# A change to a kernel

A Trainium2 kernel in raw Bass. Each change is traced through the code before it is run; then its result is given, and at the end why.

## The inputs

From the reference program:

~~~python
kernel_name = 'mk_lm_tower_d1_tok_ids1024_r4_fa41df'
~~~

The reference program's inputs, by name, type and shape:

~~~text
x: int32 [16, 256]
L0_tok_emb: float32 [8000, 256]
L0_tok_w_q: float32 [256, 256]
L0_tok_w_k: float32 [256, 256]
L0_tok_w_v: float32 [256, 256]
L0_tok_pos_enc: float32 [512, 256]
L0_attn_ln_w: float32 [256]
L0_attn_ln_b: float32 [256]
L0_attn_in_proj_w: float32 [1288, 256]
L0_attn_conv_w: float32 [768, 4]
L0_attn_conv_b: float32 [768]
L0_attn_dt_bias: float32 [8]
L0_attn_A_log: float32 [8]
L0_attn_D: float32 [8]
L0_attn_norm_w: float32 [512]
L0_attn_out_proj_w: float32 [256, 512]
L0_ffn_w_router: float32 [256, 8]
L0_ffn_w1: float32 [8, 256, 1024]
L0_ffn_w2: float32 [8, 1024, 256]
L0_ffn_bias: float32 [1, 1, 256]
~~~

## The kernel

This version passes the check below. Parts that the changes do not touch are left out, as marked.

~~~python
import concourse.bass as bass
from concourse import mybir
from contextlib import ExitStack
F32 = mybir.dt.float32
F32R = mybir.dt.float32r
BF16 = mybir.dt.bfloat16
I32 = mybir.dt.int32
U32 = mybir.dt.uint32
ALU = mybir.AluOpType
ACT = mybir.ActivationFunctionType
AX = mybir.AxisListType
P = 128
# ... lines 13 to 20 left out
    def __init__(self, sem, steps=1, credit=0):
        self.sem, self.steps, self.credit = sem, steps, credit
    def __getitem__(self, p):
        return self.sem
    def now(self, r, p, step=None):
        step = self.steps if step is None else step
        return r.value(2 * self.steps, self.credit - 2 * self.steps + p * self.steps + step)
    def before(self, r, p):
        assert self.credit == 2 * self.steps
        return r.value(2 * self.steps, (p - 1) * self.steps)
# ... lines 31 to 35 left out
    def now(self, r, p):
        return r.value(self.per_turn, self.credit)
    def before(self, r, p):
        assert self.credit == self.per_turn
        return r.value(self.per_turn, 0)
class Chain:
    def __init__(self, eng, sem, links, r=None, p=0, times=2):
        self.eng, self.sem, self.links, self.count = eng, sem, links, 0
        self.r, self.p, self.times = r, p, times
    def mark(self, ins):
        self.count += 1
        ins.then_inc(self.sem, 1)
        return self.count
    def wait(self, count=None):
        self.eng.wait_ge(self.sem, self.value(self.count if count is None else count))
# ... lines 51 to 69 left out
def lm_block(nc, tokens, emb, w_qT, w_kT, w_v, pos_encT, ln_w, ln_b, in_wT, conv_w, conv_b, dt_bias, A_log,
             D_skip, norm_w, out_wT, w_router, w1, w2, bias, out, slots_dram):
    N_TILES = tokens.shape[1]
    T = N_TILES * P
    VOCAB, DM = emb.shape
    KD = DM // P
    L = 2 * P
    NB = T // L
    PAIRS = NB // 2
    DI = out_wT.shape[0]
    NH = dt_bias.shape[1]
    HD = DI // NH
    KI = DI // P
    NS = P
    CC = DI + 2 * NS
    MC = CC // P
    TAPS = conv_w.shape[2]
    NE = w_router.shape[2]
    FF = w1.shape[1]
    KF = FF // P
    CAP = 2 * T // NE
    NSLOT = NE * CAP
    JS = CAP // P
    GW = 4 * P
    NG = CAP // GW
# ... lines 95 to 101 stand in the diff
        def sem(name):
            return ctx.enter_context(nc.semaphore(name))
# ... lines 104 to 106 left out
            return DmaSignal([sem(f"{name}{p}") for p in range(2)], per_turn, credit)
# ... lines 108 to 113 stand in the diff
        staged = w_raw[:, :, :].rearrange("p w n -> p (w n)")
        w_in = staged[:, 0:W_IN].rearrange("p (k n) -> p k n", k=KD)
        wqk_in = staged[:, W_IN:W_IN + 2 * KD * DM].rearrange("p (s k n) -> p s k n", s=2, k=KD)
# ... lines 117 to 129 left out
        w_in_hi = fb("w_in_hi", [P, KD, in_wT.shape[1]], F32R)
        w_in_lo = fb("w_in_lo", [P, KD, in_wT.shape[1]], F32R)
        w_dt = fb("w_dt", [P, KD, NH])
        w_out = fb("w_out", [P, KI, DM])
# ... lines 134 to 144 left out
        bias_b = fb("bias_b", [P, DM])
# ... lines 146 to 160 left out
        hT = [t[:, :, :] for t in hn]
# ... lines 162 to 164 left out
        xc = pair("xc", [P, MC, L])
        sz = pair("sz", [P, KD, DI])
        xs = pair("xs", [P, KD, DI])
        xdt = pair("xdt", [P, KD, DI])
        seg_hi, seg = shared(("seg_hi", [P, KD, NH, P], F32R), ("seg", [P, KD, NH, P]))
        seg_lo, y, yT = shared(("seg_lo", [P, KD, NH, P], F32R), ("y", [P, KD, DI]), ("yT", [P, KD, KI, P]))
# ... lines 171 to 174 left out
        h2 = pair("h2", [P, KD, DM])
        hb = pair("hb", [P, KD, DM])
        rows = pair("rows", [P, KD, ROW])
        v2T = pair("v2T", [P, KD, L])
# ... lines 179 to 184 left out
        dt_ = pair("dt_", [P, KD, NH]); a_ = pair("a_", [P, KD, NH])
        a_hi = pair("a_hi", [P, KD, NH], F32R); a_lo = pair("a_lo", [P, KD, NH], F32R)
        ea = pair("ea", [P, NH]); edec = pair("edec", [P, NH])
        ss = pair("ss", [P, KD]); msq = pair("msq", [P, KD]); rms = pair("rms", [P, KD])
# ... lines 189 to 198 left out
        eb = lambda name, shape, dt=F32: sb(name, shape, dt, second)
        w_hi = [eb(f"w_hi{q}", [P, 2, KD * FF], F32R) for q in range(2)]
        w_lo = [eb(f"w_lo{q}", [P, 2, KD * FF], F32R) for q in range(2)]
        xe = [eb(f"xe{q}", [P, JS, ROW]) for q in range(2)]
        xe_hi = [eb(f"xe_hi{g}", [P, KD, GW], F32R) for g in range(2)]
        xe_lo = [eb(f"xe_lo{g}", [P, KD, GW], F32R) for g in range(2)]
# ... lines 205 to 208 left out
        base = eb("base", [P, JS, DM])
        e_now = eb("e_now", [P, 1])
        is_first = [eb(f"is_first{q}", [P, JS]) for q in range(2)]
# ... lines 212 to 217 stand in the diff
        s_qk = sem("s_qk")
        s_early = sem("s_early")
        s_small = sem("s_small")
        s_win = [sem(f"s_win{k}") for k in range(KD)]
# ... lines 222 to 228 stand in the diff
        s_below = sem("s_below")
# ... lines 230 to 236 left out
        s_dump = sem("s_dump")
# ... lines 238 to 252 left out
        xs_psum = signal("xs_psum", 2); xs_ready = signal("xs_ready", 2); xdt_ready = signal("xdt_ready", 2)
# ... lines 254 to 258 left out
        y_ready = signal("y_ready", 2); ss_ready = signal("ss_ready")
# ... lines 260 to 264 left out
        hb_stored = dma_signal("hb_stored", 16, 16)
# ... lines 266 to 276 left out
        w1_split = sem("w1_split")
# ... lines 278 to 283 stand in the diff
        xe_split = sem("xe_split")
# ... lines 285 to 290 left out
        added = sem("added")
# ... lines 292 to 300 left out
        def bc(ap, shape):
            return ap.to_broadcast(shape)
        GROUPS = (2, 0, 1)
# ... lines 304 to 312 stand in the diff
        y_bank = bank[1][2:4]
        block = ctx.enter_context(nc.Block(no_gpsimd_drain=True))
        @block.sync
        def _(sp):
            sp.dma_start(tok_all[:, 0:N_TILES], tokens).then_inc(s_tok, 16)
            sp.dma_start(wqk_in[:, 0, :, :], w_qT.rearrange("(k p) n -> p k n", p=P)).then_inc(s_qk, 16)
            sp.dma_start(wqk_in[:, 1, :, :], w_kT.rearrange("(k p) n -> p k n", p=P)).then_inc(s_qk, 16)
            sp.dma_start(posT[:, :, :], pos_encT).then_inc(s_early, 16)
            sp.dma_start(wv[:, :, :], w_v.rearrange("(k p) n -> p k n", p=P)).then_inc(s_early, 16)
            sp.wait_ge(gathered[0], gathered.per_turn)
# ... lines 323 to 331 left out
            for dst, src in small:
                sp.dma_start(dst, src).then_inc(s_small, 16)
            sp.wait_ge(s_template, 1)
            for loaded in s_win:
                sp.wait_ge(loaded, 16)
# ... lines 337 to 345 stand in the diff
                         w1[0:DM, :].rearrange("(k p) f -> p k f", p=P)).then_inc(w_loaded, 16)
            sp.dma_start(w_raw[:, 1, :].rearrange("p (k f) -> p k f", k=KF),
                         w2[0:FF, :].rearrange("(k p) f -> p k f", p=P)).then_inc(w_loaded, 16)
            with sp.Fori(1, PAIRS + 1) as reg:
                r = Turn(reg)
                for p in range(2):
                    sp.wait_ge(hb_ready[p], hb_ready.now(r, p))
                    sp.dma_start(out[bass.ds(r.value(2 * L, p * L - 2 * L), L), :]
                                 .rearrange("(k p) n -> p k n", p=P), hb[p][:, :, :]).then_inc(hb_stored[p], 16)
# ... lines 355 to 378 left out
            with sp.Fori(1, NE // 2) as r:
                for q in range(2):
# ... lines 381 to 383 left out
                    sp.wait_ge(slot_info, e)
                    load_slots(e + 1, q)
            load_weights(NE - 1)
            sp.wait_ge(added, 16 * NE * JS)
            sp.wait_ge(expert_added, 2 + NE)
        @block.gpsimd
        def _(pool):
            g = nc.gpsimd
            g.memset(zero_row[:, :], 0.0)
# ... lines 393 to 398 stand in the diff
            pool.wait_ge(s_mask0, 1)
            g.affine_select(out=ident[:, :], in_=ident[:, :], compare_op=ALU.not_equal, fill=1.0, base=0,
                            pattern=[[-1, P]], channel_multiplier=1)
            g.affine_select(out=tri[:, :], in_=tri[:, :], compare_op=ALU.is_ge, fill=0.0, base=0,
                            pattern=[[1, P]], channel_multiplier=-1)
            g.affine_select(out=below[:, :], in_=below[:, :], compare_op=ALU.is_gt, fill=0.0, base=0,
# ... lines 405 to 410 stand in the diff
            g.iota(zero_row[:, C_TOK:C_TOK + 1].bitcast(I32), pattern=[[0, 1]], base=T,
                   channel_multiplier=1).then_inc(s_template, 1)
# ... lines 413 to 425 left out
            for p in range(2):
                pool.sem_inc(hb_stored[p], hb_stored.credit)
# ... lines 428 to 430 left out
            for k in range(KD):
# ... lines 432 to 440 stand in the diff
                g.tensor_tensor(w_out[:, :, :], w_out[:, :, :], bc(nw[:, :].unsqueeze(2), [P, KI, DM]), ALU.mult)\
# ... lines 442 to 481 left out
            def with_bias(r, p):
                pool.wait_ge(hb_stored[p], hb_stored.before(r, p))
                pool.wait_ge(h2_ready[p], h2_ready.now(r, p))
                g.tensor_tensor(hb[p][:, :, :], h2[p][:, :, :], bc(bias_b[:, :].unsqueeze(1), [P, KD, DM]),
                                ALU.add).then_inc(hb_ready[p], 1)
            def describe_rows(t, p):
                hold(pool, tok_next[p], tok_next.now(t, p, 0))
                hold(pool, ohs_ready[p], ohs_ready.now(t, p))
                g.tensor_copy(rows[p][:, :, C_TOK].bitcast(I32), tok_iota[:, :])
                g.tensor_copy(rows[p][:, :, C_E0], topf[p][:, :, 0])
                g.tensor_tensor(rows[p][:, :, C_W0:C_W0 + 2], top[p][:, :, 0:2],
                                bc(linv[p][:, :].unsqueeze(2), [P, KD, 2]), ALU.mult).then_inc(row_info[p], 1)
                g.tensor_tensor(tok_iota[:, :], tok_iota[:, :], tok_step[:, :], ALU.add).then_inc(tok_next[p], 1)
# ... lines 495 to 504 left out
            def free_rows(t, p):
                pool.wait_ge(scattered[p], scattered.now(t, p))
                pool.sem_inc(rows_free[p], 1)
            def half(p, f, b, t, nf, final=False):
                q = 1 - p
                if not f:
                    if b:
# ... lines 512 to 514 left out
                        pool.wait_ge(y_ready[q], y_ready.now(b, q))
                        with_bias(Turn(b.reg, b.shift - 1), q)
# ... lines 517 to 533 stand in the diff
                if not final:
# ... lines 535 to 570 left out
            def fetch_sums():
                for j in range(JS):
                    g.indirect_dma_start(base[:, j, :], None, out,
                                         bass.IndirectOffsetOnAxis(ap=tok_slot[1][:, j:j + 1], axis=0))\
                        .then_inc(fetched[j * 2 // JS], 16)
                for part in fetched:
                    pool.wait_ge(part, 16 * (JS // 2))
            def write_sums():
                pool.wait_ge(summed_up, 1)
                for j in range(JS):
                    if j >= JS // 2:
# ... lines 582 to 588 stand in the diff
                if last:
                    pool.wait_ge(slot_info, NE)
# ... lines 591 to 596 left out
        def _(act):
            sc = nc.scalar
# ... lines 599 to 601 left out
            def copy(dst, src, signal_, func=ACT.Copy, **kw):
                sc.activation(dst, src, func, **kw).then_inc(signal_, 1)
# ... lines 604 to 671 left out
            def decay(r, p, i):
                act.wait_ge(seg_psum[p], seg_psum.now(r, p, i + 1))
                c, half_ = i // 2, i % 2
                copy(seg[p][:, c, 4 * half_:4 * half_ + 4, :].rearrange("p h l -> p (h l)"),
                     bank[p][SEG_BANK[i]][:, :], decay_ready[p], ACT.Exp)
# ... lines 677 to 693 stand in the diff
            def transposed_rows(t, p):
                act.wait_ge(v2T_psum[p], v2T_psum.now(t, p))
                copy(flat(v2T[p][:, :, :]), bank[p][2][:, :], v2T_ready[p])
# ... lines 697 to 699 left out
            def half(p, f, b, t, nf, final=False):
                q = 1 - p
                if b and not f:
# ... lines 703 to 708 left out
                    x_rows(b, q, 0)
# ... lines 710 to 723 stand in the diff
                    return
# ... lines 725 to 772 left out
                    last_tap(f, p, 2)
# ... lines 774 to 779 stand in the diff
                if m == 0:
                    act.wait_ge(w_loaded, n * 32)
                    act.wait_ge(y_psum, n * JS)
# ... lines 783 to 785 left out
            def experts(r, last):
                for g in range(2 * NG):
# ... lines 788 to 797 left out
                    if last and g == 2 * NG - 2:
                        for j in (2, 3):
                            act.wait_ge(ye_ready, 2 + JS * (NE - 1) + j)
                            act.wait_ge(y_psum, Y0 + JS * (NE - 1) + j + 1)
                            sc.activation(ye[1][:, j, :], y_bank[j % 2][:, 0:DM], ACT.Copy,
# ... lines 803 to 808 stand in the diff
            vc = nc.vector
            def flat(t):
                return t.rearrange("p a b -> p (a b)")
            def heads(t):
                return t.rearrange("p (h d) -> p h d", h=NH)
# ... lines 814 to 816 left out
            prep.wait()
# ... lines 818 to 825 left out
            def embedded(r, p):
                dve.wait_ge(xT_psum[p], xT_psum.now(r, p))
                vc.scalar_tensor_tensor(out=flat(xT[p][:, :, :]), in0=bank[p][3][:, :], scalar=float(DM) ** 0.5,
# ... lines 829 to 837 stand in the diff
                routing = Chain(dve, routing_chain, ROUTING_LINKS, t, p)
                def norm_stats(ch, p, src, st6, mean_var):
                    for c in range(KD):
                        last = ch.mark(vc.bn_stats(st6[:, c, :], src[:, c, :]))
                    hold(dve, ch.sem, ch.value(last))
                    for c in range(KD):
                        last = ch.mark(vc.bn_aggr(mean_var[:, c, :], st6[:, c, :]))
                    ch.wait()
# ... lines 846 to 927 left out
                def segment_inputs(r, p, part, a_part):
# ... lines 929 to 932 left out
                    if part is seg_lo:
                        ins.then_inc(seg_in[p], 1)
                def mask_scores(r, p, where):
# ... lines 936 to 941 stand in the diff
                                     bc(dt_[p][:, c, :].unsqueeze(2), [P, NH, HD]), ALU.mult).then_inc(xdt_ready[p], 1)
                def decay_scores(r, p, c):
                    dve.wait_ge(decay_ready[p], decay_ready.now(r, p, 2 * c + 2))
                    dve.wait_ge(edec_ready[p], edec_ready.now(r, p))
                    dve.wait_ge(gm_ready[p], gm_ready.now(r, p))
                    vc.tensor_tensor(seg[p][:, c, :, :], seg[p][:, c, :, :], bc(gm[p][:, c, :].unsqueeze(1), [P, NH, P]),
                                     ALU.mult).then_inc(m_ready[c][p], 1)
# ... lines 949 to 961 left out
                def second_y(r, p):
                    back.wait(carried_y.last)
                    dve.wait_ge(skip_ready[p], skip_ready.now(r, p, 2))
                    back.mark(vc.tensor_tensor(y[p][:, 1, :], y[p][:, 1, :], xs[p][:, 1, :], ALU.add))
                    back.wait()
                    dve.wait_ge(yd_psum[p], yd_psum.now(r, p))
                    own = back.mark(vc.tensor_tensor(y[p][:, 1, :], bank[p][YD_BANK[1]][:, :], y[p][:, 1, :], ALU.add))
                    gated(r, p, 1, own)
                def mean_square(r, p):
# ... lines 971 to 982 stand in the diff
                def residual_norm(r, p):
                    own = Chain(dve, residual_chain, RESIDUAL_LINKS, r, p)
                    hold(dve, h2_ready[p], h2_ready.now(r, p))
                    norm_stats(own, p, h2[p], stats2[p], mv2[p])
# ... lines 987 to 994 stand in the diff
                    logits = bank[p][3][:, 0:KD * NE].rearrange("p (c e) -> p c e", c=KD)
                    routing.mark(vc.tensor_reduce(lmax[p][:, :], logits, AX.X, ALU.max, negate=True))
                    routing.wait()
# ... lines 998 to 1018 left out
                def slots_of(t, p):
# ... lines 1020 to 1027 left out
                    routing.wait(summed)
# ... lines 1029 to 1031 left out
                    routing.wait(kept)
                    placed = routing.mark(vc.scalar_tensor_tensor(out=sl[p][:, :], in0=sl[p][:, :],
                                                                  scalar=-float(NSLOT), in1=valid[p][:, :],
# ... lines 1035 to 1040 stand in the diff
                        routing.wait()
                q = 1 - p
                if b and not f:
                    mask_scores(b, q, p)
# ... lines 1045 to 1060 stand in the diff
                    count_choices(p)
                    back.close()
# ... lines 1063 to 1075 left out
                if f and not b:
                    dve.wait_ge(s_small, 16 * N_SMALL)
                    dve.wait_ge(s_nega, 1)
                    prep.mark(vc.tensor_scalar(neg_a[:, :], neg_a[:, :], -1.0, None, ALU.mult))
                    prep.wait()
                if t:
# ... lines 1082 to 1091 stand in the diff
                    split_hT(f, p)
                if b:
                    second_y(b, q)
                if f:
# ... lines 1096 to 1101 stand in the diff
                    conv(f, p, 0)
                if t:
# ... lines 1104 to 1106 left out
                if b:
                    mean_square(b, q)
# ... lines 1109 to 1115 stand in the diff
                    back.close()
                if t:
# ... lines 1118 to 1120 left out
            dve.sem_inc(xe_split, 1)
# ... lines 1122 to 1134 left out
            def experts(r, last):
                def slot_infos(e, q):
                    ch = Chain(dve, moe_chain_sem, MOE_LINKS, e, q)
# ... lines 1138 to 1142 left out
                    ch.wait()
                    ch.mark(vc.tensor_tensor(wd[q][:, :], wd[q][:, :], is_first[q][:, :], ALU.mult))
# ... lines 1145 to 1151 stand in the diff
                def split_x(g):
                    dve.wait_ge(xeT_psum, r * (2 * NG) + (g + 1 - 2 * NG))
                    for k in range(KD):
                        vc.tensor_copy(xe_hi[g % 2][:, k, :], x_bank[k][:, :]).then_inc(x_half, 1)
                    for k in range(KD):
                        dve.wait_ge(x_half, r * (2 * NG * KD) + (g * KD + k + 1 - 2 * NG * KD))
                        ins = vc.tensor_tensor(xe_lo[g % 2][:, k, :], x_bank[k][:, :], xe_hi[g % 2][:, k, :].bitcast(F32),
                                               ALU.subtract)
                    ins.then_inc(xe_split, 1)
# ... lines 1161 to 1166 left out
                def weigh(g):
                    q, half = g // NG, g % NG
                    for n in range(2 if last and g == 2 * NG - 2 else 4):
# ... lines 1170 to 1172 left out
                        if last and g == 2 * NG - 1 and n == 0:
                            dve.wait_ge(fetched[1], 16 * (JS // 2))
                        dve.wait_ge(y_psum, r * (2 * JS) + (Y0 + 4 * g + n + 1 - 2 * JS))
# ... lines 1176 to 1179 left out
                        else:
                            ins = vc.tensor_scalar(ye[q][:, j, :], y_bank[n % 2][:, 0:DM], w_slot[q][:, j:j + 1], None,
# ... lines 1182 to 1188 stand in the diff
                for g in range(2 * NG):
# ... lines 1190 to 1193 left out
                    if last and g == 2 * NG - 2:
                        dve.wait_ge(fetched[0], 16 * (JS // 2))
                        dve.wait_ge(ye_ready, 2 + JS * (NE - 1) + JS // 2)
# ... lines 1197 to 1205 left out
        def _(pe):
            te = nc.tensor
            def keep_clock(spare, times):
                for _ in range(times):
                    te.matmul(bank[spare][1][:, 0:P], ident[:, :], ident[:, :], start=True, stop=True)
# ... lines 1211 to 1218 left out
            def transposes(p, b, srcs):
                for n, src in enumerate(srcs):
                    ins = te.transpose(bank[p][b][:, n * P:(n + 1) * P], src, ident[:, :])
                return ins
# ... lines 1223 to 1226 left out
            def half(p, f, b, t, nf, final=False):
# ... lines 1228 to 1247 left out
                def attend(r, p):
# ... lines 1249 to 1259 left out
                def project(p, dst, transposed, k, tokens_, columns, first_, last_):
# ... lines 1261 to 1263 left out
                    for n, (h_, w_) in enumerate(pairs_):
                        ins = te.matmul(dst, *((w_, h_) if transposed else (h_, w_)), start=first_ and n == 0,
# ... lines 1266 to 1273 stand in the diff
                            ins = te.matmul(bank[p][1][:, c * NH:(c + 1) * NH], hT[p][:, k, c * P:(c + 1) * P],
# ... lines 1275 to 1308 left out
                def segment_sums(r, p, i):
# ... lines 1310 to 1317 left out
                    if i == 3:
                        pe.wait_ge(xs_ready[p], xs_ready.now(r, p, 1))
                        pe.wait_ge(xdt_ready[p], xdt_ready.now(r, p, 1))
                    for part in (seg_hi, seg_lo):
                        ins = te.matmul(bank[p][SEG_BANK[i]][:, :], below_r[:, :],
# ... lines 1323 to 1335 stand in the diff
                    pe.wait_ge(bs_ready[p], bs_ready.now(r, p))
                    pe.wait_ge(xdec_ready[p], xdec_ready.now(r, p))
                    te.matmul(bank[p][3][:, :], bs[p][:, :], xdec[p][:, :], start=True, stop=True)\
                        .then_inc(state_psum[p], 1)
# ... lines 1340 to 1346 stand in the diff
                                        xdt[p][:, c, h * HD:(h + 1) * HD], start=True, stop=True)
                    ins.then_inc(yd_psum[p], 1)
# ... lines 1349 to 1353 left out
                def to_yT(r, p, c):
# ... lines 1355 to 1372 stand in the diff
                        pe.wait_ge(v_ready[p], v_ready.now(f, p))
                    transposes(p, 2, [rows[p][:, c, k * P:(k + 1) * P] for k in range(KD) for c in range(KD)])\
                        .then_inc(v2T_psum[p], 1)
                def route(t, p):
# ... lines 1377 to 1382 left out
                def choices_before(t, p):
                    pe.wait_ge(ohs_ready[p], ohs_ready.now(t, p))
                    for c in range(KD):
                        dst = bank[p][3][:, CHOICES + c * NE:CHOICES + (c + 1) * NE]
                        te.matmul(dst, before_b[:, :], ohs[p][:, c, :], start=True, stop=False)
                        for cc in range(c):
                            te.matmul(dst, ones_b[:, :], ohs[p][:, cc, :], start=False, stop=False)
                        ins = te.matmul(dst, ones_b[:, :], oh_sum[:, :], start=False, stop=True)
                    ins.then_inc(pos_psum[p], 1)
                q = 1 - p
                if b and not f:
                    project_z(b, q, 0)
                    project_z(b, q, 1)
# ... lines 1396 to 1406 stand in the diff
                    chunk_state(b, q)
                    own_chunk(b, q, 0)
# ... lines 1409 to 1426 stand in the diff
                    choices_before(t, p)
# ... lines 1428 to 1462 left out
                if not b:
                    keep_clock(q, FILL["hT"])
                if f:
# ... lines 1466 to 1475 stand in the diff
                if f:
# ... lines 1477 to 1503 left out
            def experts(r, last):
# ... lines 1505 to 1526 left out
                def second_product(g):
                    q = g // NG
                    pe.wait_ge(w2_split, r * 2 + (q - 1))
                    for j in range(4):
                        pe.wait_ge(ye_ready, r * (2 * JS) + (4 * g + j + 1 - 2 * JS))
# ... lines 1532 to 1538 left out
                        ins.then_inc(y_psum, 1)
# ... lines 1540 to 1552 stand in the diff
                    first_product(g)
# ... lines 1554 to 1558 left out
def kernel(x, L0_tok_emb, L0_tok_w_q, L0_tok_w_k, L0_tok_w_v, L0_tok_pos_enc, L0_attn_ln_w, L0_attn_ln_b,
# ... lines 1560 to 1564 left out
    A = np.asarray
    x = A(x)
    nb, length = x.shape
    tokens = nb * length
    dm = A(L0_tok_emb).shape[1]
    ne, _, ff = A(L0_ffn_w1).shape
# ... lines 1571 to 1589 left out
    arrays, aps = {}, {}
# ... lines 1591 to 1597 stand in the diff
    return r.results[0]["out"][:tokens].reshape(nb, length, dm)
~~~

## The check

Each version is built for the chip and then run in the instruction-level simulator with its race detector on. The run must end, and the outputs must be finite and agree with the reference within bounds. A version can fail by a data race, a semaphore race, a deadlock, NaN or inf, wrong values, a read of memory that it has not written, or a refusal by the build. The simulator fills memory that was never written with NaN and refuses most reads of bytes that still belong to an earlier tile.

## Change 1, to the kernel above

~~~diff
--- before.py
+++ after.py
@@ -95,7 +95,7 @@
     ROW = slots_dram.shape[1]
     C_W0, C_E0, C_TOK = DM, DM + 2, DM + 3
     assert (L, KD, MC, NS, TAPS) == (256, 2, 6, 128, 4) and NH * P == 1024 and NE == 8 and HD * NH == 4 * P
-    FRONT_LINKS, BACK_LINKS, RESIDUAL_LINKS, ROUTING_LINKS, MOE_LINKS, N_EARLY, N_SMALL = 29, 4, 4, 14, 3, 2, 10
+    FRONT_LINKS, BACK_LINKS, RESIDUAL_LINKS, ROUTING_LINKS, MOE_LINKS, N_EARLY, N_SMALL = 29, 4, 4, 14, 4, 2, 10
     with ExitStack() as ctx:
         def sb(name, shape, dt=F32, c=ctx):
             return c.enter_context(nc.sbuf_tensor(name, shape, dt))
@@ -108,6 +108,8 @@
         ident = sb("ident", [P, P])
         w_raw = sb("w_raw", [P, 2, KD * FF])
         zero_row = sb("zero_row", [P, ROW])
+        warm = sb("warm", [P, 1])
+        spare_row = sb("spare_row", [P, JS])
         tok_iota = sb("tok_iota", [P, KD], I32)
         tok_step = sb("tok_step", [P, KD], I32)
         W_IN = KD * in_wT.shape[1]
@@ -212,6 +214,7 @@
         wd = [eb(f"wd{q}", [P, JS]) for q in range(2)]
         w_slot = [eb(f"w_slot{q}", [P, JS]) for q in range(2)]
         tok_slot = [eb(f"tok_slot{q}", [P, JS], I32) for q in range(2)]
+        unfilled = [eb(f"unfilled{q}", [P, JS]) for q in range(2)]
         second.close()
         bank = [[ctx.enter_context(nc.psum_tensor(f"bank{p}{i}", [P, 512], F32)) for i in range(4)]
                 for p in range(2)]
@@ -222,7 +225,6 @@
         s_wout = sem("s_wout")
         w_out_ready = sem("w_out_ready")
         w_in_split = sem("w_in_split")
-        w_in_low0 = sem("w_in_low0")
         s_tok = sem("s_tok")
         hold.counts = {nc.vector.engine: sem("dve_held"), nc.gpsimd.engine: sem("pool_held")}
         s_clamped = sem("s_clamped")
@@ -278,6 +280,8 @@
         w2_split = sem("w2_split")
         xe_loaded = [dma_signal(f"xe{half_}_loaded", 16) for half_ in range(NG)]
         first_rows = sem("first_rows")
+        first_half = sem("first_half")
+        first_high = sem("first_high")
         slot_info = sem("slot_info")
         xeT_psum = sem("xeT_psum")
         x_half = sem("x_half")
@@ -304,9 +308,9 @@
         XBC_BANK, Z_BANK, SEG_BANK = (2, 0, 3), (2, 0), (1, 3, 0, 2)
         CHOICES = KD * NE
         XS_BANK, YD_BANK, YT_BANK = (2, 1), (1, 0), (3, 1)
-        FILL = dict(t=4, scores=4, attend=7, hT=30, dt=12)
-        DRAIN = dict(rows=2, seg0=2, rows1=8, state=6, yT1=5, out=4)
-        LAST = dict(v2T=19, route=2, choices=8)
+        FILL = dict(t=4, scores=4, attend=5, hT=18, dt=8)
+        DRAIN = dict(rows=2, seg0=1, seg2=8, state=2, out=2)
+        LAST = dict(v2T=10, route=2, choices=9)
         PER_TURN = 2 * NG * KF
         h_bank = bank[0]
         x_bank = bank[1][0:2]
@@ -337,9 +341,9 @@
             sp.wait_ge(s_wout, 16)
             sp.dma_start(slots_dram.rearrange("(n p) c -> p n c", p=P),
                          zero_row[:, :].unsqueeze(1).to_broadcast([P, NSLOT // P, ROW])).then_inc(s_fill, 16)
-            sp.dma_start(out[T:T + P, :], zero_row[:, 0:DM]).then_inc(s_dump, 16)
-            sp.wait_ge(w_in_split, KD + 1)
-            sp.wait_ge(w_in_low0, 1)
+            sp.dma_start(out[T:T + CAP, :].rearrange("(j p) n -> p j n", p=P),
+                         zero_row[:, 0:DM].unsqueeze(1).to_broadcast([P, JS, DM])).then_inc(s_dump, 16)
+            sp.wait_ge(w_in_split, 2 * KD)
             sp.wait_ge(w_out_ready, 1)
             sp.wait_ge(s_wqk, 1)
             sp.dma_start(w_raw[:, 0, :].rearrange("p (k f) -> p k f", k=KD),
@@ -393,6 +397,7 @@
             for m, val in ((ident, 0.0), (tri, 1.0), (below, 1.0), (before_b, 1.0), (ones_b, 1.0)):
                 g.memset(m[:, :], val)
             g.memset(neg_half[:, :], -0.5)
+            g.memset(warm[:, :], 0.0)
             g.memset(tok_step[:, :], L)
             g.memset(oh_sum[:, :], 0.0)
             g.memset(tok_all[:, N_TILES:], 0).then_inc(s_mask0, 1)
@@ -405,6 +410,8 @@
                             pattern=[[-1, P]], channel_multiplier=1)
             g.affine_select(out=before_b[:, :], in_=before_b[:, :], compare_op=ALU.is_gt, fill=0.0, base=0,
                             pattern=[[1, P]], channel_multiplier=-1)
+            g.iota(spare_row[:, :], pattern=[[P, JS]], base=0, channel_multiplier=0,
+                   allow_small_or_imprecise_dtypes=True)
             g.iota(e_iota[:, :], pattern=[[1, NE]], base=0, channel_multiplier=0,
                    allow_small_or_imprecise_dtypes=True)
             g.iota(tok_iota[:, :], pattern=[[P, KD]], base=0, channel_multiplier=1).then_inc(s_masks, 1)
@@ -432,9 +439,11 @@
                 pool.wait_ge(s_win[k], 16)
                 g.tensor_copy(w_in_hi[:, k, :], w_in[:, k, :]).then_inc(w_in_split, 1)
             g.tensor_copy(w_dt[:, :, :], w_in[:, :, DI + CC:])
-            pool.wait_ge(w_in_split, KD)
-            g.tensor_tensor(w_in_lo[:, 1, :], w_in[:, 1, :], w_in_hi[:, 1, :].bitcast(F32), ALU.subtract)\
-                .then_inc(w_in_split, 1)
+            def low_half(k):
+                pool.wait_ge(w_in_split, KD + k)
+                g.tensor_tensor(w_in_lo[:, k, :], w_in[:, k, :], w_in_hi[:, k, :].bitcast(F32), ALU.subtract)\
+                    .then_inc(w_in_split, 1)
+            low_half(0)
             def scale_w_out():
                 pool.wait_ge(s_wout, 16)
                 pool.wait_ge(s_small, 16 * N_SMALL)
@@ -517,17 +526,15 @@
                         second_root(t, p)
                         gated_root(b, q)
                         with_bias(t, p)
-                        describe_rows(t, p)
                         second_root(b, q)
-                        with_bias(b, q)
-                    else:
-                        describe_rows(t, p)
+                    describe_rows(t, p)
                     scatter_rows(t, p)
-                    free_rows(t, p)
                     return
                 if b:
                     decayed_x(b, q)
                 norm_roots(f, p)
+                if not b:
+                    low_half(1)
                 if b:
                     skip_x(b, q, 0)
                     skip_x(b, q, 1)
@@ -582,7 +589,7 @@
                         hold(pool, ye_ready, 2 + JS * (NE - 1) + j + 1)
                     g.indirect_dma_start(out, bass.IndirectOffsetOnAxis(ap=tok_slot[1][:, j:j + 1], axis=0),
                                          ye[1][:, j, :], None).then_inc(added, 16)
-                    pool.wait_ge(added, 16 * (JS * (NE - 1) + j + 1))
+                pool.wait_ge(added, 16 * JS * NE)
                 pool.sem_inc(expert_added, 1)
             def experts(r, last):
                 add_results(r * 2 - 1, 0)
@@ -677,17 +684,24 @@
             def end_decay(r, p):
                 act.wait_ge(decay_ready[p], decay_ready.now(r, p, 2))
                 copy(edec[p][:, :], seg[p][:, 0, :, P - 1], edec_ready[p])
+            def late_rows(r, p):
+                act.wait_ge(xdt_ready[p], xdt_ready.now(r, p))
+                copy(xs[p][:, 1, :], bank[1 - p][2][:, :], xs_ready[p])
             def x_rows(r, p, c):
                 act.wait_ge(xs_psum[p], xs_psum.now(r, p, c + 1))
                 copy(xs[p][:, c, :], bank[p][XS_BANK[c]][:, :], xs_ready[p])
             def state(r, p):
                 act.wait_ge(state_psum[p], state_psum.now(r, p))
                 copy(st[p][:, :], bank[p][3][:, :], st_ready[p])
+            def square(r, p, c):
+                act.wait_ge(y_ready[p], y_ready.now(r, p, c + 1))
+                ins = sc.activation(sz[p][:, c, :], y[p][:, c, :], ACT.Square, accum_out=ss[p][:, c:c + 1])
+                if c == KD - 1:
+                    ins.then_inc(ss_ready[p], 1)
             def squares(r, p):
                 act.wait_ge(y_ready[p], y_ready.now(r, p))
                 for c in range(KD):
-                    ins = sc.activation(sz[p][:, c, :], y[p][:, c, :], ACT.Square, accum_out=ss[p][:, c:c + 1])
-                ins.then_inc(ss_ready[p], 1)
+                    square(r, p, c)
             def transposed_y(r, p, c):
                 act.wait_ge(yT_psum[p], yT_psum.now(r, p, c + 1))
                 copy(flat(yT[p][:, c, :, :]), bank[p][YT_BANK[c]][:, :], yT_ready[p])
@@ -710,14 +724,15 @@
                     decay(b, q, 0)
                     decay(b, q, 1)
                     end_decay(b, q)
-                    x_rows(b, q, 1)
                     carry_exp(b, q)
                     decay(b, q, 2)
                     decay(b, q, 3)
+                    late_rows(b, q)
                     state(b, q)
+                    square(b, q, 0)
                     transposed_y(b, q, 0)
+                    square(b, q, 1)
                     transposed_y(b, q, 1)
-                    squares(b, q)
                     norm_2(t, p)
                     transposed_rows(t, p)
                     router_exp(t, p)
@@ -774,6 +789,7 @@
                 if b:
                     squares(b, q)
             run_batches(sc.Fori, half, PAIRS)
+            sc.activation(warm[:, :], warm[:, :], ACT.Gelu_apprx_tanh)
             act.wait_ge(part_done, 1)
             act.sem_inc(hhi_ready, H_BANKS)
             def high_weights(n, q, m):
@@ -803,6 +819,8 @@
                                           scale=w_slot[1][:, j:j + 1]).then_inc(ye_ready, 1)
             for m in range(CHUNKS):
                 high_weights(1, 0, m)
+            act.wait_ge(xeT_psum, 1)
+            sc.activation(xe_hi[0][:, 1, :], x_bank[1][:, :], ACT.Copy).then_inc(first_high, 1)
             run_experts(sc.Fori, experts)
         @block.vector
         def _(dve):
@@ -829,9 +847,6 @@
                                         in1=flat(posT[:, :, :]), op0=ALU.mult, op1=ALU.add).then_inc(xT_ready[p], 1)
             dve.wait_ge(s_early, 16 * N_EARLY)
             embedded(Turn(1), 0)
-            dve.wait_ge(w_in_split, 1)
-            vc.tensor_tensor(w_in_lo[:, 0, :], w_in[:, 0, :], w_in_hi[:, 0, :].bitcast(F32), ALU.subtract)\
-                .then_inc(w_in_low0, 1)
             def half(p, f, b, t, nf, final=False):
                 front = Chain(dve, front_chain, FRONT_LINKS, f, p)
                 back = Chain(dve, back_chain, BACK_LINKS, b, 1 - p)
@@ -936,6 +951,10 @@
                     dve.wait_ge(bs_ready[p], bs_ready.now(r, p))
                     vc.tensor_tensor(gm[p][:, :, :], bank[where][3][:, P:3 * P].rearrange("p (c l) -> p c l", c=KD),
                                      bc(tri[:, :].unsqueeze(1), [P, KD, P]), ALU.mult).then_inc(gm_ready[p], 1)
+                def times_dt_early(r, p):
+                    dve.wait_ge(xs_psum[p], xs_psum.now(r, p))
+                    vc.tensor_tensor(heads(xdt[p][:, 1, :]), heads(bank[1 - p][2][:, :]),
+                                     bc(dt_[p][:, 1, :].unsqueeze(2), [P, NH, HD]), ALU.mult).then_inc(xdt_ready[p], 1)
                 def times_dt(r, p, c):
                     dve.wait_ge(xs_ready[p], xs_ready.now(r, p, c + 1))
                     vc.tensor_tensor(heads(xdt[p][:, c, :]), heads(bank[p][XS_BANK[c]][:, :]),
@@ -971,12 +990,12 @@
                     dve.wait_ge(ss_ready[p], ss_ready.now(r, p))
                     vc.tensor_scalar(msq[p][:, :], ss[p][:, :], 1.0 / DI, EPS, ALU.mult, ALU.add)\
                         .then_inc(msq_ready[p], 1)
-                def residual_sum(r, p):
+                def residual_sum(r, p, where):
                     dve.wait_ge(out_psum[p], out_psum.now(r, p))
                     dve.wait_ge(rms_ready[p], rms_ready.now(r, p))
                     dve.wait_ge(hu_ready[p], hu_ready.now(r, p))
                     for c in range(KD):
-                        ins = vc.scalar_tensor_tensor(out=h2[p][:, c, :], in0=bank[p][0][:, c * DM:(c + 1) * DM],
+                        ins = vc.scalar_tensor_tensor(out=h2[p][:, c, :], in0=bank[where][0][:, c * DM:(c + 1) * DM],
                                                       scalar=rms[p][:, c:c + 1], in1=hu[p][:, c, :],
                                                       op0=ALU.mult, op1=ALU.add)
                     ins.then_inc(h2_ready[p], 1)
@@ -987,8 +1006,8 @@
                     vc.tensor_scalar(lm2[p][:, :], mv2[p][:, :, 0], -1.0, None, ALU.mult)
                     vc.tensor_scalar(lv2[p][:, :], mv2[p][:, :, 1], EPS, None, ALU.add).then_inc(lv2_ready[p], 1)
                     own.close()
-                def residual(r, p):
-                    residual_sum(r, p)
+                def residual(r, p, where):
+                    residual_sum(r, p, where)
                     residual_norm(r, p)
                 def router_in(t, p):
                     dve.wait_ge(logit_psum[p], logit_psum.now(t, p))
@@ -1035,6 +1054,10 @@
                                                                   op0=ALU.add, op1=ALU.mult))
                     routing.wait(placed)
                     vc.tensor_scalar(slot[p][:, :], sl[p][:, :], float(NSLOT), None, ALU.add).then_inc(slot_ready[p], 1)
+                def with_bias(r, p):
+                    dve.wait_ge(hb_stored[p], hb_stored.before(r, p))
+                    vc.tensor_tensor(hb[p][:, :, :], h2[p][:, :, :], bc(bias_b[:, :].unsqueeze(1), [P, KD, DM]),
+                                     ALU.add).then_inc(hb_ready[p], 1)
                 def count_choices(p):
                     for c in range(KD):
                         routing.mark(vc.tensor_tensor(oh_sum[:, :], oh_sum[:, :], ohs[p][:, c, :], ALU.add))
@@ -1045,16 +1068,16 @@
                     segment_inputs(b, q, seg_hi, a_hi)
                     times_dt(b, q, 0)
                     segment_inputs(b, q, seg_lo, a_lo)
+                    times_dt_early(b, q)
                     decay_scores(b, q, 0)
-                    times_dt(b, q, 1)
                     decay_scores(b, q, 1)
-                    residual_sum(t, p)
+                    residual_sum(t, p, p)
                     first_y(b, q)
                     carried_y(b, q)
                     second_y(b, q)
                     residual_norm(t, p)
                     mean_square(b, q)
-                    residual(b, q)
+                    residual(b, q, p)
                     router_in(t, p)
                     router_top(t, p)
                     slots_of(t, p)
@@ -1082,10 +1105,11 @@
                     router_in(t, p)
                 if b:
                     times_dt(b, q, 1)
+                if b:
+                    decay_scores(b, q, 1)
                 if t:
                     router_top(t, p)
                 if b:
-                    decay_scores(b, q, 1)
                     first_y(b, q)
                     carried_y(b, q)
                 if f:
@@ -1096,6 +1120,8 @@
                     dt_in(f, p)
                 if t:
                     slots_of(t, p)
+                if not f:
+                    with_bias(t, p)
                 if nf:
                     embedded(nf, q)
                 if f:
@@ -1109,7 +1135,7 @@
                 if f:
                     conv(f, p, 2)
                 if b and nf:
-                    residual(b, q)
+                    residual(b, q, q)
                 if f:
                     front.close()
                 if b:
@@ -1145,7 +1171,11 @@
                     ch.wait()
                     vc.tensor_tensor(w_slot[q][:, :], wd[q][:, :], xe[q][:, :, C_W0 + 1], ALU.add)
                     vc.tensor_scalar(e_now[:, :], e_now[:, :], 1.0, None, ALU.add)
-                    ch.mark(vc.tensor_copy(tok_slot[q][:, :], xe[q][:, :, C_TOK].bitcast(I32)))
+                    ch.mark(vc.scalar_tensor_tensor(out=unfilled[q][:, :], in0=xe[q][:, :, C_TOK].bitcast(I32),
+                                                    scalar=float(T), in1=spare_row[:, :], op0=ALU.is_ge, op1=ALU.mult))
+                    ch.wait()
+                    ch.mark(vc.tensor_tensor(tok_slot[q][:, :], xe[q][:, :, C_TOK].bitcast(I32), unfilled[q][:, :],
+                                             ALU.add))
                     hold(dve, ch.sem, ch.value(ch.count))
                     dve.sem_inc(slot_info, 1)
                     ch.close()
@@ -1182,7 +1212,14 @@
                                                    ALU.mult)
                         ins.then_inc(ye_ready, 1)
                 if last is None:
-                    split_x(0)
+                    dve.wait_ge(first_half, 1)
+                    vc.tensor_copy(xe_hi[0][:, 0, :], x_bank[0][:, :]).then_inc(x_half, 1)
+                    dve.wait_ge(x_half, 1)
+                    vc.tensor_tensor(xe_lo[0][:, 0, :], x_bank[0][:, :], xe_hi[0][:, 0, :].bitcast(F32), ALU.subtract)\
+                        .then_inc(x_half, 1)
+                    dve.wait_ge(first_high, 1)
+                    vc.tensor_tensor(xe_lo[0][:, 1, :], x_bank[1][:, :], xe_hi[0][:, 1, :].bitcast(F32), ALU.subtract)\
+                        .then_inc(xe_split, 1)
                     slot_infos(Turn(1), 0)
                     low_weights(1, 0, 1, w2_split)
                     return
@@ -1266,8 +1303,7 @@
                                         stop=last_ and n == 2)
                     return ins
                 def project_dt(r, p):
-                    pe.wait_ge(w_in_split, KD + 1)
-                    pe.wait_ge(w_in_low0, 1)
+                    pe.wait_ge(w_in_split, 2 * KD)
                     pe.wait_ge(hT_ready[p], hT_ready.now(r, p))
                     for c in range(KD):
                         for k in range(KD):
@@ -1323,13 +1359,13 @@
                                         part[p][:, c, 4 * half:4 * half + 4, :].rearrange("p h l -> p (h l)"),
                                         start=part is seg_hi, stop=part is seg_lo)
                     ins.then_inc(seg_psum[p], 1)
-                def x_to_rows(r, p, c):
+                def x_to_rows(r, p, c, where=None):
                     if c == 0:
                         pe.wait_ge(sz_ready[p], sz_ready.now(r, p, 1))
                         pe.wait_ge(xc_ready[p], xc_ready.now(r, p))
-                    else:
+                    elif where is None:
                         pe.wait_ge(decay_ready[p], decay_ready.now(r, p, 1))
-                    transposes(p, XS_BANK[c], [xc[p][:, m, c * P:(c + 1) * P] for m in range(KI)])\
+                    transposes(p if where is None else where, XS_BANK[c] if where is None else 2, [xc[p][:, m, c * P:(c + 1) * P] for m in range(KI)])\
                         .then_inc(xs_psum[p], 1)
                 def chunk_state(r, p):
                     pe.wait_ge(decay_ready[p], decay_ready.now(r, p, 2))
@@ -1340,7 +1376,8 @@
                 def own_chunk(r, p, c):
                     pe.wait_ge(m_ready[c][p], m_ready[c].now(r, p))
                     if c == 0:
-                        pe.wait_ge(xs_ready[p], xs_ready.now(r, p, 2))
+                        if f:
+                            pe.wait_ge(xs_ready[p], xs_ready.now(r, p, 2))
                         pe.wait_ge(xdt_ready[p], xdt_ready.now(r, p, 2))
                     for h in range(NH):
                         ins = te.matmul(bank[p][YD_BANK[c]][:, h * HD:(h + 1) * HD], seg[p][:, c, h, :],
@@ -1355,18 +1392,18 @@
                     pe.wait_ge(y_ready[p], y_ready.now(r, p, c + 1))
                     transposes(p, YT_BANK[c], [y[p][:, c, k * P:(k + 1) * P] for k in range(KI)])\
                         .then_inc(yT_psum[p], 1)
-                def project_rows(r, p, c):
+                def project_rows(r, p, c, where):
                     pe.wait_ge(w_out_ready, 1)
                     pe.wait_ge(yT_ready[p], yT_ready.now(r, p, c + 1))
                     for k in range(KI):
-                        ins = te.matmul(bank[p][0][:, c * DM:(c + 1) * DM], yT[p][:, c, k, :], w_out[:, k, :],
+                        ins = te.matmul(bank[where][0][:, c * DM:(c + 1) * DM], yT[p][:, c, k, :], w_out[:, k, :],
                                         start=(k == 0), stop=(k == KI - 1))
                     if c == KD - 1:
                         ins.then_inc(out_psum[p], 1)
                 def project_out(r, p):
                     pe.wait_ge(yT_ready[p], yT_ready.now(r, p))
                     for c in range(KD):
-                        project_rows(r, p, c)
+                        project_rows(r, p, c, p)
                 def to_v2T(t, p):
                     pe.wait_ge(v2_ready[p], v2_ready.now(t, p))
                     if f:
@@ -1396,11 +1433,11 @@
                     state_inputs(b, q, p)
                     keep_clock(p, DRAIN["rows"])
                     x_to_rows(b, q, 0)
+                    x_to_rows(b, q, 1, p)
                     keep_clock(p, DRAIN["seg0"])
                     segment_sums(b, q, 0)
                     segment_sums(b, q, 1)
-                    keep_clock(p, DRAIN["rows1"])
-                    x_to_rows(b, q, 1)
+                    keep_clock(p, DRAIN["seg2"])
                     segment_sums(b, q, 2)
                     segment_sums(b, q, 3)
                     keep_clock(p, DRAIN["state"])
@@ -1409,18 +1446,18 @@
                     from_state(b, q)
                     own_chunk(b, q, 1)
                     to_yT(b, q, 0)
-                    pe.wait_ge(y_ready[q], y_ready.now(b, q))
-                    project_rows(b, q, 0)
+                    pe.wait_ge(h2_ready[p], h2_ready.now(t, p))
+                    project_rows(b, q, 0, p)
                     to_yT(b, q, 1)
                     keep_clock(p, DRAIN["out"])
-                    project_rows(b, q, 1)
+                    project_rows(b, q, 1, p)
                     to_v2T(t, p)
                     route(t, p)
-                    choices_before(t, p)
                     return
                 if not f:
                     keep_clock(p, LAST["v2T"])
                     to_v2T(t, p)
+                    choices_before(t, q)
                     keep_clock(p, LAST["route"])
                     route(t, p)
                     keep_clock(p, LAST["choices"])
@@ -1466,10 +1503,11 @@
                     to_hT(f, p)
                 if b:
                     from_state(b, q)
+                if b:
+                    own_chunk(b, q, 1)
                 if t:
                     choices_before(t, p)
                 if b:
-                    own_chunk(b, q, 1)
                     to_yT(b, q, 0)
                 if not b:
                     keep_clock(q, FILL["dt"])
@@ -1540,13 +1578,13 @@
                 if last is None:
                     pe.wait_ge(xe_split, 1)
                     pe.wait_ge(first_rows, 16)
-                    for j in range(4):
-                        if j == 2:
-                            pe.wait_ge(xe_loaded[0][0], 16)
-                        for k in range(KD):
+                    for k, signal_ in ((0, first_half), (1, xeT_psum)):
+                        for j in range(4):
+                            if k == 0 and j == 2:
+                                pe.wait_ge(xe_loaded[0][0], 16)
                             ins = te.transpose(x_bank[k][:, j * P:(j + 1) * P], xe[0][:, j, k * P:(k + 1) * P],
                                                ident[:, :])
-                    ins.then_inc(xeT_psum, 1)
+                        ins.then_inc(signal_, 1)
                     keep_clock(0, 6)
                     return
                 for g in range(2 * NG):
@@ -1591,7 +1629,7 @@
     for name, a in laid_out.items():
         arrays[name] = np.ascontiguousarray(a)
         aps[name] = nc.dram_tensor(name, a.shape, mybir.dt.from_np(a.dtype), kind="ExternalInput").ap()
-    aps["out"] = nc.dram_tensor("out", (tokens + P, dm), F32, kind="ExternalOutput").ap()
+    aps["out"] = nc.dram_tensor("out", (tokens + 2 * tokens // ne, dm), F32, kind="ExternalOutput").ap()
     aps["slots_dram"] = nc.dram_tensor("slots_dram", (2 * tokens, dm + 4), F32).ap()
     lm_block(nc, **aps)
     r = run_bass_kernel_spmd(nc, [arrays], core_ids=[0])
~~~

### Trace

1. The diff in order.
- `MOE_LINKS` 3→4; permanent SBUF `warm` [P,1] and `spare_row` [P,JS]; `unfilled{q}` in the second region.
- Semaphore `w_in_low0` goes; `first_half` and `first_high` come.
- Filler counts in `FILL`, `DRAIN`, `LAST`.
- SP: zero rows `out[T:T+CAP]`; waits on `w_in_split` at `2 * KD`.
- Pool: `warm` memset, `spare_row` iota, `low_half(k)`, drain order, `free_rows` and `with_bias(b, q)` removed, one `added` wait after the scatters.
- ACT: `late_rows`, `square` per chunk, a Gelu warm-up, `xe_hi[0][:, 1]`.
- DVE: `times_dt_early`, `where` for the residual, `with_bias`, earlier `decay_scores(b, q, 1)`, `unfilled`, a split first expert.
- PE: x rows of chunk 1 into `bank[p][2]`, output projection into `bank[p][0]`, moved `choices_before`, transposes by k.
- Host: `out` has T + 2T/NE rows.

2. `w_in_split`: two increments come from the high copies. `low_half(0)` waits 2 and makes 3; `low_half(1)` waits 3 and makes 4 = `2 * KD`. SP and `project_dt` wait 4. `low_half(1)` sits under `if not b` past the `not f` return, so it runs only in the first half, once.
Can it starve? It follows `norm_roots(f, p)`, which feeds hT, and `project_dt` itself waits `hT_ready`; the norm precedes the use of `w_in_lo`. SP stalls a little longer before its w_raw loads, but its small loads were issued earlier. `w_dt`'s read of the staging stands ahead of both low halves on Pool. No cycle shows.

3. Spare rows: the template gives T+p. `unfilled` is (tok >= T)·128j, so `tok_slot` becomes T+p+128j, at most T+CAP-1 for j = JS-1. `out` holds T+CAP rows on the host side, and SP zeroes the CAP spare ones. Filled tokens are below T and get 0. An expert sees a token once, so the JS scatters in `write_sums` name different rows if a slot's partition matches its template row; the load layout of `xe` is left out. Their overlap without intermediate waits is therefore harmless, and the wait for `16 * JS * NE` still demands every completion. The Trainium skill's DMA page warns that unordered DMAs may land in any order; distinct rows need none.

4. Chain in `slot_infos`: marks are one hidden, `wd`, `unfilled`, `tok_slot`: four, matching 4 if the hidden part has the one that 3 implied before. `ch.wait()` stands between writing `unfilled` and reading it, as the Vector page requires for a read after write. Both inputs are in SBUF at partition 0, and the int32 stream is converted, exact below 2^24. `spare_row` is written before `s_masks` on Pool, long before the first expert.

5. Drain, chunk 1 in `bank[p][2]`: here b lies in q, t in p. Who last read `bank[p][2]`? In the half before, batch p was b, and after its seg 3 `from_state` wrote there; DVE's `carried_y` read that, and PE's `to_yT(…,1)` waited `y_ready` 2, which follows the read. The transposes are thus ordered after that read.
DVE waits both `xs_psum` steps, reads, and raises `xdt_ready` to its second step; ACT's `late_rows` waits for that step and then reads. The two engines are never in the bank together.
The next write there is `to_v2T(t, p)`. PE no longer waits `xs_ready` 2 in `own_chunk`. Is it ordered after ACT's read? `second_y` waits `skip_ready` 2, and skip_x scales `xs[:, 1]`, needing `xs_ready`; `y_ready` 2 gates `to_yT(b, q, 1)`, which precedes `to_v2T`. The body of skip_x is left out, but its operand is read only after `xs_ready` in any sensible reading. Closed through that chain.

6. Does dropping the `xs_ready` wait hurt `bank[q][1]`, where `own_chunk(0)` writes? Its last content is seg 0, and `m_ready[0]` waits `decay_ready` 2. `bank[q][2]` is protected by the i == 3 waits. Closed.

7. Output into `bank[p][0]`: this still holds t's projection until `residual_sum(t, p, p)`. PE waits `h2_ready[p]` before `project_rows(b, q, 0, p)`. DVE issues that residual before `first_y`, and nothing it needs comes from PE's later work. `residual(b, q, p)` reads the same bank under `out_psum[q]`. The removed `y_ready` wait reappears in `to_yT(b, q, 1)`. Both chunks use separate columns; the second `start=True` clears bits after chunk 0 is complete. Closed.

8. ACT's drain: `square(0)` waits `y_ready` 1, `square(1)` waits 2, and `ss_ready` is raised only by the last. The dump into `sz` chunk c follows the gating of that chunk. `late_rows` after decay 3 needs DVE's `times_dt_early`, which needs the early transposes and `x_rows(0)`. PE's to_yT(0) depends on no square. No cycle.

9. `choices_before(t, p)` leaves the drain, and the final half calls `choices_before(t, q)`. Last halves: drain has p=0, t=(PAIRS,0), b=(PAIRS,1); final has p=1, t=(PAIRS,1). So q=0 with turn PAIRS is the missing one. DVE's drain waits in `slots_of` for `pos_psum[0]`. PE reaches it after `to_v2T(t, 1)`, which needs `v2_ready[1]`: that rests on `residual(b, q, p)`, issued on DVE before `router_in`, and on Pool's `second_root(b, q)`, now ahead of `describe_rows` and `scatter_rows`. ACT's drain work ends with `router_exp`, met by `router_in` before `slots_of`. No cycle. `oh_sum` is read before `count_choices(0)`, which follows `slots_of`.

10. Steady half: DVE's `decay_scores(b, q, 1)` now precedes `router_top`, and PE's `own_chunk(b, q, 1)` precedes `choices_before`. The orders agree. Decay 3 depends on segment sums, not on `router_top`.

11. DVE `with_bias(t, p)` in the final half replaces Pool's `with_bias(b, q)`: same batch (PAIRS,1). `h2` was awaited by `hold` in `residual_norm`; `bias_b` comes under `s_small`, waited by DVE in the first half. It waits `hb_stored`, so the earlier store from `hb[p]` has completed. One increment each turn remains.

12. Removed `free_rows` freed only the last turn of each parity. But it also made Pool wait for `scattered`. Do the slot loads still wait for that? SP's lines 355 to 378 and the source of `part_done` are left out, so this cannot be settled here.

13. First expert: PE fills `x_bank[0]` and raises `first_half`, then `x_bank[1]` and `xeT_psum` to 1. The wait for later rows stands in k=0, ahead of all k=1 reads. DVE raises `x_half` to 2, equal to KD as before. ACT writes `xe_hi[0][:, 1]` and raises `first_high`; DVE reads that bank only afterwards and raises `xe_split`. PE's use of both halves is covered by `xe_split`. The banks are separate between PE and DVE.

14. `warm` is zeroed by Pool in the preamble; ACT touches it after all batches. The new `DRAIN` keys match each printed use.

15. Weighing: every printed line closes. The riskiest new access is `project_rows` into `bank[p][0]`, closed by `pe.wait_ge(h2_ready[p], h2_ready.now(t, p))`. What remains is the unseen wait on `scattered`, which would show as a data race. The forecast is a pass.

Verdict before the run: it passes the check (chance of passing: 73 in 100).

### Result

The version passed the check.

## Why change 1 passed

A near version failed with a data race:

~~~text
RaceCondition: Single-core race (core 0)
WRITE(out) without proper synchronization with prior op WRITE(out) that updates added to 992, but this WRITE only waited on added >= 896. Both are SDMA packets (numbered per (queue, engine) ring, over the whole run, in the order their producers registered them): prior is packet #165 on SWDGE queue 0 (qPoolDynamic) engine 0; current is packet #166 on SWDGE queue 0 (qPoolDynamic) engine 0: same ring (engine 0), but no packet from #165 up to (not including) #166 carries DMB or WB, and a bit on the later packet itself orders nothing before it. Remedy: DMB or WB on the earlier packet (or one betwee [cut]
[cut]
~~~

From that version to this one (the hunks that bear on the fault; one other is left out):

~~~diff
--- before.py
+++ after.py
@@ -110,4 +110,5 @@
         zero_row = sb("zero_row", [P, ROW])
         warm = sb("warm", [P, 1])
+        spare_row = sb("spare_row", [P, JS])
         tok_iota = sb("tok_iota", [P, KD], I32)
         tok_step = sb("tok_step", [P, KD], I32)
@@ -214,4 +215,5 @@
         w_slot = [eb(f"w_slot{q}", [P, JS]) for q in range(2)]
         tok_slot = [eb(f"tok_slot{q}", [P, JS], I32) for q in range(2)]
+        unfilled = [eb(f"unfilled{q}", [P, JS]) for q in range(2)]
         second.close()
         bank = [[ctx.enter_context(nc.psum_tensor(f"bank{p}{i}", [P, 512], F32)) for i in range(4)]
@@ -340,5 +342,6 @@
             sp.dma_start(slots_dram.rearrange("(n p) c -> p n c", p=P),
                          zero_row[:, :].unsqueeze(1).to_broadcast([P, NSLOT // P, ROW])).then_inc(s_fill, 16)
-            sp.dma_start(out[T:T + P, :], zero_row[:, 0:DM]).then_inc(s_dump, 16)
+            sp.dma_start(out[T:T + CAP, :].rearrange("(j p) n -> p j n", p=P),
+                         zero_row[:, 0:DM].unsqueeze(1).to_broadcast([P, JS, DM])).then_inc(s_dump, 16)
             sp.wait_ge(w_in_split, 2 * KD)
             sp.wait_ge(w_out_ready, 1)
@@ -408,4 +411,6 @@
             g.affine_select(out=before_b[:, :], in_=before_b[:, :], compare_op=ALU.is_gt, fill=0.0, base=0,
                             pattern=[[1, P]], channel_multiplier=-1)
+            g.iota(spare_row[:, :], pattern=[[P, JS]], base=0, channel_multiplier=0,
+                   allow_small_or_imprecise_dtypes=True)
             g.iota(e_iota[:, :], pattern=[[1, NE]], base=0, channel_multiplier=0,
                    allow_small_or_imprecise_dtypes=True)
@@ -1167,5 +1172,9 @@
                     vc.tensor_tensor(w_slot[q][:, :], wd[q][:, :], xe[q][:, :, C_W0 + 1], ALU.add)
                     vc.tensor_scalar(e_now[:, :], e_now[:, :], 1.0, None, ALU.add)
-                    ch.mark(vc.tensor_copy(tok_slot[q][:, :], xe[q][:, :, C_TOK].bitcast(I32)))
+                    ch.mark(vc.scalar_tensor_tensor(out=unfilled[q][:, :], in0=xe[q][:, :, C_TOK].bitcast(I32),
+                                                    scalar=float(T), in1=spare_row[:, :], op0=ALU.is_ge, op1=ALU.mult))
+                    ch.wait()
+                    ch.mark(vc.tensor_tensor(tok_slot[q][:, :], xe[q][:, :, C_TOK].bitcast(I32), unfilled[q][:, :],
+                                             ALU.add))
                     hold(dve, ch.sem, ch.value(ch.count))
                     dve.sem_inc(slot_info, 1)
@@ -1621,5 +1630,5 @@
         arrays[name] = np.ascontiguousarray(a)
         aps[name] = nc.dram_tensor(name, a.shape, mybir.dt.from_np(a.dtype), kind="ExternalInput").ap()
-    aps["out"] = nc.dram_tensor("out", (tokens + P, dm), F32, kind="ExternalOutput").ap()
+    aps["out"] = nc.dram_tensor("out", (tokens + 2 * tokens // ne, dm), F32, kind="ExternalOutput").ap()
     aps["slots_dram"] = nc.dram_tensor("slots_dram", (2 * tokens, dm + 4), F32).ap()
     lm_block(nc, **aps)
~~~

The easiest place to break was `write_sums`. The change takes `pool.wait_ge(added, 16 * (JS * (NE - 1) + j + 1))` out of the loop and leaves one `pool.wait_ge(added, 16 * JS * NE)` at the end, so the last expert's scatters into `out` are in flight together. That is sound only if no two of them name the same row.

Real tokens differ within an expert. Unfilled slots do not: the template's `base=T, channel_multiplier=1` gives row T+p in every column j. The near version copied that value straight into `tok_slot`, and its `out` had only P spare rows, so two columns with the same unfilled partition could write one row. Its message shows this kind of pair: a WRITE(out) that waited only for `added >= 896`, against a prior WRITE(out) that brings `added` to 992. With 896 = 16·JS·(NE-1) and NE = 8, JS is 8, and 992 belongs to j = 5 of the last expert.

Here `unfilled` adds 128j, from `pattern=[[P, JS]]`, to rows at or above T. Column j then owns T+128j to T+128j+127, inside the CAP spare rows now allocated and zeroed. The rule that unordered writes must not overlap comes from the message and the Trainium skill's DMA page.

On a chip. No chip run of this version is shown, and a pass in the simulator leaves that open.

The trace in hindsight. The forecast was right. Step 3 decided it: distinct rows per column, with the final wait kept for completion. It rested on the left-out load layout of `xe`, as it said.

Step 9 is true of the new order but loose in its "now", in "Pool's `second_root(b, q)`, now ahead of `describe_rows` and `scatter_rows`": in the drain branch it stood between `describe_rows` and `scatter_rows` before, so only its place against `describe_rows` changed.

Step 4 inferred one hidden mark, and step 5 the unseen body of skip_x. The pass shows, for the simulator, that neither step 12's doubt over the removed `free_rows` nor those two guesses hid a fault.

To carry over. When per-scatter waits are removed so that several indirect writes are in flight, check that every row they write, including the filler rows of unfilled slots, is distinct across all of them, and that the destination has rows for each.
